# A change to a kernel

A Trainium2 kernel in raw Bass. Each change is traced through the code before it is run; then its result is given, and at the end why.

## The inputs

The reference program's inputs, by name, type and shape:

~~~text
L0_attn_tokens: float32 [1, 2048, 128]
L0_attn_wq: float32 [8, 128, 64]
L0_attn_wk: float32 [8, 128, 64]
L0_attn_wv: float32 [8, 128, 64]
L0_attn_wo: float32 [8, 64, 128]
L0_attn_w_lr: float32 [128, 2]
L0_attn_w_target: float32 [128, 128]
L0_attn_w_gates: float32 [128, 8]
L0_attn_rms_w: float32 [128]
L0_ffn_Wg: float32 [128, 16]
L0_ffn_W1: float32 [16, 128, 256]
L0_ffn_b1: float32 [16, 256]
L0_ffn_W11: float32 [16, 128, 256]
L0_ffn_b11: float32 [16, 256]
L0_ffn_W2: float32 [16, 256, 128]
L0_ffn_b2: float32 [16, 128]
L0_ffn_Ws1: float32 [128, 512]
L0_ffn_bs1: float32 [512]
L0_ffn_Ws11: float32 [128, 512]
L0_ffn_bs11: float32 [512]
L0_ffn_Ws2: float32 [512, 128]
L0_ffn_bs2: float32 [128]
~~~

## The kernel

This version passes the check below. Parts that the changes do not touch are left out, as marked.

~~~python
import concourse.bass as bass
from concourse import mybir
from contextlib import ExitStack
def attention_moe_layer(nc, tokens, wq, wk, wv, wo, w_gates, rms_w, Wg, W1, b1, W11, b11, W2, b2,
                        Ws1, bs1, Ws11, bs11, Ws2, bs2, out):
    f32, f32r, bf16 = mybir.dt.float32, mybir.dt.float32r, mybir.dt.bfloat16
    i32, u32 = mybir.dt.int32, mybir.dt.uint32
    ALU, ACT, X = mybir.AluOpType, mybir.ActivationFunctionType, mybir.AxisListType.X
    P = 128
    N, D = tokens.shape[1], tokens.shape[2]
    HEADS, DH = wq.shape[0], wq.shape[2]
    E, H = W1.shape[0], W1.shape[2]
    HS = Ws1.shape[1]
    NT = N // P
    PAIRS = HEADS // 2
    BANK = 512
    BT = BANK // P
    NC = N // BANK
    TOPK = 2
    UP = 2 * H
    HB = H // P
    SB = HS // P
    SLOT_TILES = TOPK * N // P + E
    SLOTS = SLOT_TILES * P
    ROUND = 4
    ROUNDS = SLOT_TILES // ROUND + 1
    IDS = 8
    RMS_EPS = 2.0 ** -23
    LN_EPS = 1e-5
    SCALE = DH ** -0.5
    MASKED = -1e30
    ORDER = list(range(0, NT, 2)) + list(reversed(range(1, NT, 2)))
    chunks = [[(c, min(BANK, (t + 1) * P - c * BANK)) for c in range(t // BT + 1)] for t in ORDER]
    QK_FILLS = 4 * NC
    V_FILLS = NC
    GROUPS = 2 * sum(len(c) for c in chunks)
    FILLS = QK_FILLS + V_FILLS + GROUPS
    RING = 4
    first = {}
    for s in range(NT):
        for h in range(2):
            first[s, h] = 2 * sum(len(c) for c in chunks[:s]) + h * len(chunks[s])
    def first_fill(s, h):
        return QK_FILLS + V_FILLS + first[s, h]
    def group_end(s, h):
        return first[s, h] + len(chunks[s])
    def step_units(s):
        units = []
        if s < NT:
            units += [("scores", s, h, c, w) for h in range(2) for c, w in chunks[s]]
        stages = [units]
        if 1 <= s <= NT:
            stages.append([("turn", s - 1, h, c, w) for h in range(2) for c, w in chunks[s - 1]])
        if 2 <= s < NT + 2:
            stages.append([("times_v", s - 2, 0, c, w) for c, w in chunks[s - 2]])
        if s >= 3:
            stages.append([("times_wo", s - 3, 0, 0, 0)])
        return spread(stages)
    def spread(stages):
        placed = [((i + 0.5) / len(u), k, x) for k, u in enumerate(stages) for i, x in enumerate(u)]
        return [x for _, _, x in sorted(placed, key=lambda y: y[:2])]
    STEPS = [x for s in range(NT) for x in step_units(s)]
    DRAIN = [step_units(s) for s in range(NT, NT + 3)]
    PROJECT = [("project", n, 0, 0, 0) for n in range(QK_FILLS + V_FILLS)]
    share = -(-QK_FILLS // len(DRAIN))
    DRAIN_PROJECT = [x for k, u in enumerate(DRAIN)
                     for x in spread([u, PROJECT[:QK_FILLS][k * share:(k + 1) * share]])] + PROJECT[QK_FILLS:]
    DRAIN = [x for u in DRAIN for x in u]
    ctx = ExitStack()
    with ctx:
        def sb(name, shape, dt, stack=ctx):
            return stack.enter_context(nc.sbuf_tensor(name, shape, dt))
        def sem(name):
            return ctx.enter_context(nc.semaphore(name))
        x_acc = sb("x_acc", [P, NT, D], f32)
        ws_up = sb("ws_up", [P, 2, HS], f32)
        ws_down = sb("ws_down", [P, SB, D], f32)
        wq_sb = sb("wq_sb", [P, HEADS, DH], f32)
        wk_sb = sb("wk_sb", [P, HEADS, DH], f32)
# ... lines 80 to 97 left out
        ones_b = sb("ones_b", [P, P], bf16)
        tri_b = sb("tri_b", [P, P], bf16)
        attn = ExitStack()
        tT = sb("tT", [P, N], f32, attn)
        q_hl = [sb(f"q_hl{h}", [P, N], f32r, attn) for h in range(2)]
        k_h = [sb(f"k_h{h}", [P, N], f32r, attn) for h in range(2)]
        k_l = [sb(f"k_l{h}", [P, N], f32r, attn) for h in range(2)]
        v_sb = sb("v_sb", [P, NT, P], f32, attn)
        probs = [[sb(f"probs{b}{h}", [P, N], f32, attn) for h in range(2)] for b in range(2)]
        xn = probs[0][0][:, :].rearrange("p (n d) -> p n d", d=D)
        probsT = [[sb(f"probsT{b}{h}", [P, NT, P], f32, attn) for h in range(2)] for b in range(2)]
        wqk_d = sb("wqk_d", [P, 4, 2, DH], f32, attn)
        wo_p = sb("wo_p", [P, D], f32, attn)
        outT = [[sb(f"outT{b}{h}", [P, P], f32, attn) for h in range(2)] for b in range(2)]
        gate1 = sb("gate1", [P, NT, HEADS], f32, attn)
        cmax = sb("cmax", [P, 2, NC], f32, attn)
        nmax = sb("nmax", [P, 2 * NT], f32, attn)
        rsum = sb("rsum", [P, 2 * NT], f32, attn)
        rden = sb("rden", [P, 2, 2], f32, attn)
# ... lines 117 to 128 left out
        routed = sb("routed", [P, NT * E], bf16, moe)
        rank = sb("rank", [P, NT, E], f32, moe)
        before = sb("before", [P, NT + 1, E], f32, moe)
# ... lines 132 to 149 left out
        rows = sb("rows", [P, TOPK, NT, D + 1], f32, moe)
# ... lines 151 to 157 left out
        y_sb = sb("y_sb", [P, 2, D], f32, moe)
        yg = sb("yg", [P, TOPK, NT, D], f32, moe)
        moe.close()
        x_sorted = nc.dram_tensor("x_sorted", (SLOTS, D + 1), f32, kind="Internal").ap()
        y_rows = nc.dram_tensor("y_rows", (TOPK * N + SLOTS, D), f32, kind="Internal").ap()
        def bank(name):
            return ctx.enter_context(nc.psum_tensor(name, [P, BANK], f32))
        ps_s = [bank(f"ps_s{i}") for i in range(RING)]
        ps_t = [bank(f"ps_t{i}") for i in range(2)]
        ps_pv = bank("ps_pv")
        ps_wo = bank("ps_wo")
        x_in, w_in, wo_in, gw_in = sem("x_in"), sem("w_in"), sem("wo_in"), sem("gw_in")
        moe_in, shw_in, bias_in, brow_in = sem("moe_in"), sem("shw_in"), sem("bias_in"), sem("brow_in")
        out_done = sem("out_done")
        zero_set, zfill, consts, ident_set = sem("zero_set"), sem("zfill"), sem("consts"), sem("ident_set")
        pool_step = sem("pool_step")
        dve_step, act_step = sem("dve_step"), sem("act_step")
        bias_split = sem("bias_split")
        ms_ready, std_ready, xn_ready, xnT_ready, tT_ready = (sem(n) for n in (
            "ms_ready", "std_ready", "xn_ready", "xnT_ready", "tT_ready"))
        z_ready, ez_ready, gate_ready = sem("z_ready"), sem("ez_ready"), sem("gate_ready")
        pair_w, pair_wo = sem("pair_w"), sem("pair_wo")
        fill, freed, high = sem("fill"), sem("freed"), sem("high")
        row_max, exp_done = sem("row_max"), sem("exp_done")
        turned, moved0, moved1 = sem("turned"), sem("moved0"), sem("moved1")
        pv_done, out_ready, wo_done, acc_done = sem("pv_done"), sem("out_ready"), sem("wo_done"), sem("acc_done")
        loop_step = sem("loop_step")
        var_ready, ln_std, x1_ready = sem("var_ready"), sem("ln_std"), sem("x1_ready")
        x1T_psum, x1T_ready = sem("x1T_psum"), sem("x1T_ready")
        lg_psum, lg_ready, gexp = sem("lg_psum"), sem("lg_ready"), sem("gexp")
        routed_ready, count_psum, slots_ready, expert_ready = (sem(n) for n in (
            "routed_ready", "count_psum", "slots_ready", "expert_ready"))
# ... lines 190 to 198 left out
        hidT_psum, hidT_ready, down_e, y_ready = (sem(n) for n in (
            "hidT_psum", "hidT_ready", "down_e", "y_ready"))
        fin_var, fin_std, fin_ready = sem("fin_var"), sem("fin_std"), sem("fin_ready")
        def loaded(n, b):
            return (n + (2 - b)) * 8
        def expert_slots(engine, slot):
            slot(0, -1, up=False, turn_hidden=False, down=False)
            slot(0, 0, turn_hidden=False, down=False)
            slot(0, 1, down=False)
            slot(0, 2)
            slot(0, 3)
            with engine.Fori(1, ROUNDS - 2) as r:
                for j in range(ROUND):
                    slot(r, j)
            slot(ROUNDS - 2, 0)
            slot(ROUNDS - 2, 1)
            slot(ROUNDS - 2, 2)
            slot(ROUNDS - 2, 3, turn_next=False)
            slot(ROUNDS - 1, 0, up=False, turn_next=False)
            slot(ROUNDS - 1, 1, up=False, turn_next=False, turn_hidden=False)
        ONE = 1
        block = ctx.enter_context(nc.Block())
        @block.sync
        def _(sp):
            for s in (wo_done, pv_done, turned, freed, moved0, moved1, out_ready, acc_done):
                sp.sem_inc(s, ONE)
            sp.dma_start(x_acc[:, :, :], tokens[0].rearrange("(n p) d -> p n d", p=P)).then_inc(x_in, 16)
            sp.dma_start(rmsw[:, :], rms_w.rearrange("(p a) -> p a", a=1)).then_inc(gw_in, 16)
            sp.dma_start(wgate_sb[:, :], w_gates).then_inc(gw_in, 16)
            sp.dma_start(wr_sb[:, :], Wg).then_inc(gw_in, 16)
            sp.dma_start(wq_sb[:, :, :], wq.rearrange("h d e -> d h e")).then_inc(w_in, 16)
            sp.dma_start(wk_sb[:, :, :], wk.rearrange("h d e -> d h e")).then_inc(w_in, 16)
            sp.dma_start(wv_sb[:, :].rearrange("d (h e) -> d h e", h=HEADS),
                         wv.rearrange("h d e -> d h e")).then_inc(w_in, 16)
# ... lines 233 to 237 left out
                sp.dma_start(bs_col[:, 0, :], bs1.rearrange("(m p) -> p m", p=P)).then_inc(shw_in, 16)
                sp.dma_start(bs_col[:, 1, :], bs11.rearrange("(m p) -> p m", p=P)).then_inc(shw_in, 16)
            sp.dma_start(bs2_all[:, :], bs2.rearrange("(a d) -> a d", a=1).to_broadcast([P, D])).then_inc(shw_in, 16)
            sp.dma_start(ws_up[:, 0, :], Ws1).then_inc(shw_in, 16)
            sp.dma_start(ws_up[:, 1, :], Ws11).then_inc(shw_in, 16)
            sp.dma_start(ws_down[:, :, :], Ws2.rearrange("(m p) d -> p m d", p=P)).then_inc(shw_in, 16)
            sp.wait_ge(zero_set, 2)
            view = x_sorted.rearrange("(g n p) d -> g p n d", p=P, n=BT)
            for g in range(SLOT_TILES // BT):
                sp.dma_start(view[g, :, :, 0:D], zeros[:, :].rearrange("p (n d) -> p n d", d=D)).then_inc(zfill, 16)
            with nc.allow_non_contiguous_dma("one number of each row, 24 KB"):
                sp.dma_start(x_sorted.rearrange("(n p) d -> p n d", p=P)[:, :, D].bitcast(i32),
                             empty_row[:, :]).then_inc(zfill, 16)
            sp.wait_ge(bias_split, 1)
            for k in range(3):
                sp.dma_start(bias_rows[k:k + 1, :].rearrange("a (e n) -> a e n", e=E),
                             bias_s[:, k, :]).then_inc(brow_in, 16)
            sp.wait_ge(acc_done, ONE + PAIRS * NT)
            sp.dma_start(w_up[:, :, 0:H], W1.rearrange("e d h -> d e h")).then_inc(moe_in, 16)
            sp.dma_start(w_up[:, :, H:], W11.rearrange("e d h -> d e h")).then_inc(moe_in, 16)
# ... lines 258 to 261 left out
            with sp.Fori(1, SLOT_TILES // 2) as i:
                for b in range(2):
                    sp.wait_ge(xgT_psum, i * 2 + (b - 1))
                    sp.wait_ge(row_noted, i * 2 + (b - 1))
                    sp.dma_start(xg[:, b, :], x_sorted[bass.ds(i * (2 * P) + b * P, P), :]).then_inc(xg_in[b], 16)
            for b in range(2):
                sp.wait_ge(y_out[b], 16 * (SLOT_TILES // 2))
# ... lines 269 to 279 left out
        def _(pool):
            nc.gpsimd.memset(ident[:, :], 0.0).then_inc(pool_step, 1)
            nc.gpsimd.memset(mask_b[:, :], 0.0).then_inc(pool_step, 1)
            nc.gpsimd.memset(tri_b[:, :], 1.0).then_inc(pool_step, 1)
            nc.gpsimd.memset(ones_b[:, :], 1.0).then_inc(consts, 1)
            nc.gpsimd.memset(ones3[:, :], 1.0).then_inc(consts, 1)
            nc.gpsimd.memset(zeros[:, :], 0.0).then_inc(zero_set, 1)
            for b in range(2):
                for h in range(2):
                    nc.gpsimd.memset(outT[b][h][:, :], 0.0).then_inc(consts, 1)
            nc.gpsimd.memset(ident_b[:, :], 0.0).then_inc(pool_step, 1)
            nc.gpsimd.iota(empty_row[:, :], pattern=[[P, SLOT_TILES]], base=TOPK * N,
                           channel_multiplier=1).then_inc(zero_set, 1)
# ... lines 293 to 298 left out
                                    fill=MASKED, base=0, pattern=[[-1, P]], channel_multiplier=1).then_inc(consts, 1)
            nc.gpsimd.affine_select(out=tri_b[:, :], in_=tri_b[:, :], compare_op=ALU.is_gt, fill=0.0,
                                    base=0, pattern=[[1, P]], channel_multiplier=-1).then_inc(consts, 1)
            pool.wait_ge(w_in, 48)
            pool.wait_ge(wo_in, 16)
            def project_weights(p):
                for n, w in enumerate((wq_sb, wk_sb)):
                    for a in range(2):
                        nc.gpsimd.tensor_copy(wqk_d[:, 2 * n:2 * n + 2, a, :],
                                              w[:, bass.ds(p * 2, 2), :]).then_inc(pair_w, 1)
            def out_weights(p):
                nc.gpsimd.tensor_copy(wo_p[:, :], wo_sb[:, bass.ds(p, 1), :]
                                      .rearrange("d a e -> d (a e)")).then_inc(pair_wo, 1)
            project_weights(0)
            out_weights(0)
            with pool.Fori(1, PAIRS) as p:
                pool.wait_ge(fill, (p - 1) * FILLS + QK_FILLS)
                project_weights(p)
                pool.wait_ge(wo_done, p * NT + ONE)
                out_weights(p)
            pool.wait_ge(acc_done, ONE + PAIRS * NT)
            nc.gpsimd.iota(ie[:, :, :], pattern=[[0, NT], [1, E]], base=0, channel_multiplier=0,
                           allow_small_or_imprecise_dtypes=True).then_inc(pool_step, 1)
            nc.gpsimd.iota(it[:, :, :, :], pattern=[[ROUND, ROUNDS], [1, IDS], [0, E]], base=-2, channel_multiplier=0,
                           allow_small_or_imprecise_dtypes=True).then_inc(pool_step, 1)
            nc.gpsimd.iota(rows[:, :, :, D].bitcast(i32), pattern=[[N, TOPK], [P, NT]], base=0,
                           channel_multiplier=1).then_inc(pool_step, 1)
# ... lines 326 to 334 left out
            def send(n, b):
                pool.wait_ge(row_noted, n + 1)
                nc.gpsimd.tensor_copy(row_now[:, b:b + 1], row_all[:, bass.ds(n, 1)]).then_inc(row_set, 1)
                pool.wait_ge(row_set, n + 1)
                pool.wait_ge(y_ready, n + 1)
                pool.sem_inc(sent, 1)
                nc.gpsimd.indirect_dma_start(
                    out=y_rows, out_offset=bass.IndirectOffsetOnAxis(ap=row_now[:, b:b + 1], axis=0),
                    in_=y_sb[:, b, :], in_offset=None).then_inc(y_out[b], 16)
            for b in range(2):
                send(b, b)
# ... lines 346 to 350 left out
        def _(act):
# ... lines 352 to 354 left out
            nc.scalar.activation(gate1[:, :, :].rearrange("p n h -> p (n h)"), ps_t[0][:, 0:NT * HEADS], ACT.Exp,
                                 scale=-1.0).then_inc(ez_ready, 1)
            def project(p, n):
                if n < QK_FILLS:
                    w, c = n // NC, n % NC
                    act.wait_ge(fill, p * FILLS + (n + 1))
                    dst = q_hl[w] if w < 2 else k_h[w - 2]
                    nc.scalar.activation(dst[:, c * BANK:(c + 1) * BANK], ps_s[n % RING][:, :],
                                         ACT.Copy).then_inc(high, 1)
            for _, n, *_ in PROJECT:
                project(0, n)
            with act.Fori(0, PAIRS) as p:
                def exps(s, h):
                    w = (ORDER[s] + 1) * P
                    row = slice(2 * s + h, 2 * s + h + 1)
                    act.wait_ge(row_max, p * (2 * NT) + (2 * s + h + 1))
                    nc.scalar.activation(probs[s % 2][h][:, 0:w], probs[s % 2][h][:, 0:w], ACT.Exp,
                                         bias=nmax[:, row], scale=SCALE,
                                         accum_out=rsum[:, row]).then_inc(exp_done, 1)
                def move(s, h, c, w):
                    g = first[s, h] + c
                    if g % 2 == 0:
                        if s >= 2:
                            act.wait_ge(pv_done, p * NT + (ONE + s - 1))
                        act.wait_ge(turned, p * GROUPS + (ONE + g + 1))
                        nc.scalar.activation(
                            probsT[s % 2][h][:, c * BT:c * BT + w // P, :].rearrange("p n i -> p (n i)"),
                            ps_t[0][:, 0:w], ACT.Copy).then_inc(moved0, 1)
                def unload(s):
                    act.wait_ge(pv_done, p * NT + (ONE + s + 1))
                    act.wait_ge(wo_done, p * NT + (ONE + max(s - 1, 0)))
                    for h in range(2):
                        rows = slice(h * DH, (h + 1) * DH)
                        nc.scalar.activation(outT[s % 2][h][rows, :], ps_pv[rows, 0:P], ACT.Copy).then_inc(out_ready, 1)
                def run(units):
                    for stage, s, h, c, w in units:
                        if stage == "project":
                            project((p + 1).with_bounds(max_val=PAIRS - 1), s)
                        elif stage == "scores" and (c, w) == chunks[s][-1]:
                            exps(s, h)
                        elif stage == "turn":
                            move(s, h, c, w)
                        elif stage == "times_v" and (c, w) == chunks[s][-1]:
                            unload(s)
# ... lines 399 to 405 left out
            act.wait_ge(x1_ready, NT)
            nc.scalar.activation(rows[:, 1, :, 0:D], rows[:, 0, :, 0:D], ACT.Copy).then_inc(rows_ready, 1)
            act.wait_ge(gexp, 1)
            nc.scalar.activation(gat[:, 1, :], gat[:, 0, :], ACT.Exp).then_inc(gexp, 1)
# ... lines 410 to 418 left out
            def expert_slot(r, j, up=True, turn_next=True, turn_hidden=True, down=True):
                n, b, o = r * ROUND + j, j % 2, 1 - j % 2
                if up:
                    act.wait_ge(up_e, n + 1)
                    nc.scalar.activation(sil[:, b, :], ps_s[b][:, 0:H], ACT.Silu).then_inc(sil_e, 1)
                if turn_next:
                    act.wait_ge(xgT_psum, n + 2)
                    nc.scalar.activation(xgT[:, o, :], ps_t[o][:, 0:P], ACT.Copy).then_inc(xgT_ready, 1)
                if down:
                    if not isinstance(n, int) or n >= 4:
                        act.wait_ge(y_out[b], loaded(n - 4, b))
                    act.wait_ge(down_e, n - 1)
                    nc.scalar.activation(y_sb[:, b, :], (ps_pv, ps_wo)[b][:, 0:D], ACT.Copy).then_inc(y_ready, 1)
            expert_slots(act, expert_slot)
            for c in range(NC):
                cols = slice(c * BT, (c + 1) * BT)
                act.wait_ge(fin_var, c + 1)
                nc.scalar.activation(rstd[:, 0, cols], rstd[:, 1, cols], ACT.Sqrt).then_inc(fin_std, 1)
        @block.vector
        def _(dve):
            steps = [0]
            def link(ins):
                steps[0] += 1
                ins.then_inc(dve_step, 1)
                dve.wait_ge(dve_step, steps[0])
            dve.wait_ge(x_in, 16)
            for t in range(NT):
                ins = nc.vector.tensor_tensor_reduce(out=xn[:, t, :], in0=x_acc[:, t, :], in1=x_acc[:, t, :],
                                                     scale=1.0 / D, scalar=RMS_EPS, op0=ALU.mult, op1=ALU.add,
                                                     accum_out=stat[:, 0, t:t + 1])
            ins.then_inc(ms_ready, 1)
            dve.wait_ge(bias_in, 48)
            link(nc.vector.tensor_copy(bias_s[:, 0, :], bias_e[:, :]))
# ... lines 452 to 465 left out
            dve.wait_ge(ez_ready, 1)
            nc.vector.tensor_scalar(gate1[:, :, :], gate1[:, :, :], 1.0, None, ALU.add).then_inc(gate_ready, 1)
            dve.wait_ge(gate_ready, 1)
            dve.wait_ge(consts, 8)
            def project(p, n):
                w, c = n // NC, n % NC
                cols = slice(c * BANK, (c + 1) * BANK)
                if n >= QK_FILLS:
                    dve.wait_ge(fill, p * FILLS + (n + 1))
                    dve.wait_ge(pv_done, p * NT + ONE)
                    ins = nc.vector.tensor_copy(v_sb[:, c * BT:(c + 1) * BT, :].rearrange("p n e -> p (n e)"),
                                                ps_s[n % RING][:, :])
                else:
                    dve.wait_ge(high, p * QK_FILLS + (n + 1))
                    if w < 2:
                        ins = nc.vector.tensor_tensor(q_hl[w][DH:, cols], ps_s[n % RING][DH:, :],
                                                      q_hl[w][DH:, cols].bitcast(f32), ALU.subtract)
                    else:
                        ins = nc.vector.tensor_tensor(k_l[w - 2][:, cols], ps_s[n % RING][:, :],
                                                      k_h[w - 2][:, cols].bitcast(f32), ALU.subtract)
                ins.then_inc(freed, 1)
            for _, n, *_ in PROJECT:
                project(0, n)
            LINKS = 5 * NT
            with dve.Fori(0, PAIRS) as p:
                count = [0]
                def link_in(ins):
                    count[0] += 1
                    ins.then_inc(loop_step, 1)
                    dve.wait_ge(loop_step, p * LINKS + count[0])
                def scores(s, h, c, w):
                    n = first_fill(s, h) + c
                    if c == 0 and s >= 2:
                        dve.wait_ge(turned, p * GROUPS + (ONE + group_end(s - 2, h)))
                    dve.wait_ge(fill, p * FILLS + (n + 1))
                    nc.vector.tensor_scalar(
                        probs[s % 2][h][:, c * BANK:c * BANK + w], ps_s[n % RING][:, 0:w], 1.0, None,
                        ALU.mult, ALU.max, accum_out=cmax[:, h, c:c + 1]).then_inc(freed, 1)
                    if c == len(chunks[s]) - 1:
                        row = slice(2 * s + h, 2 * s + h + 1)
                        dve.wait_ge(freed, p * FILLS + (ONE + n + 1))
                        link_in(nc.vector.tensor_reduce(nmax[:, row], cmax[:, h, 0:c + 1], X, ALU.max, negate=True))
                        nc.vector.tensor_scalar(nmax[:, row], nmax[:, row], SCALE, None, ALU.mult).then_inc(row_max, 1)
                def move(s, h, c, w):
                    g = first[s, h] + c
                    if g % 2 == 1:
                        if s >= 2:
                            dve.wait_ge(pv_done, p * NT + (ONE + s - 1))
                        dve.wait_ge(turned, p * GROUPS + (ONE + g + 1))
                        nc.vector.tensor_copy(
                            probsT[s % 2][h][:, c * BT:c * BT + w // P, :].rearrange("p n i -> p (n i)"),
                            ps_t[1][:, 0:w]).then_inc(moved1, 1)
                def add(s):
                    t = ORDER[s]
                    dve.wait_ge(exp_done, p * (2 * NT) + (2 * s + 2))
                    r = rden[:, s % 2, :]
                    link_in(nc.vector.tensor_tensor(r, rsum[:, 2 * s:2 * s + 2],
                                                    gate1[:, t, bass.ds(p * 2, 2)], ALU.mult))
                    link_in(nc.vector.reciprocal(r, r))
                    dve.wait_ge(wo_done, p * NT + (ONE + s + 1))
                    link_in(nc.vector.scalar_tensor_tensor(
                        out=x_acc[:, t, :], in0=ps_wo[:, 0:D], scalar=rden[:, s % 2, 0:1], in1=x_acc[:, t, :],
                        op0=ALU.mult, op1=ALU.add))
                    nc.vector.scalar_tensor_tensor(
                        out=x_acc[:, t, :], in0=ps_wo[:, D:2 * D], scalar=rden[:, s % 2, 1:2], in1=x_acc[:, t, :],
                        op0=ALU.mult, op1=ALU.add).then_inc(acc_done, 1)
                def run(units):
                    for stage, s, h, c, w in units:
                        if stage == "project":
                            project((p + 1).with_bounds(max_val=PAIRS - 1), s)
                        elif stage == "scores":
                            scores(s, h, c, w)
                        elif stage == "turn":
                            move(s, h, c, w)
                        elif stage == "times_wo":
                            add(s)
# ... lines 542 to 550 left out
            def statistics(src, tiles):
                for t in tiles:
                    ins = nc.vector.bn_stats(bn[:, t, :], src(t))
                link(ins)
                for t in tiles:
                    ins = nc.vector.bn_aggr(mv[:, t, :], bn[:, t, :])
                link(ins)
# ... lines 558 to 565 left out
            for c in range(NC):
                dve.wait_ge(x1T_psum, c + 1)
                nc.vector.tensor_copy(xT[:, c * BANK:(c + 1) * BANK], ps_s[c][:, :]).then_inc(x1T_ready, 1)
            dve.wait_ge(lg_psum, 1)
            link(nc.vector.tensor_copy(logits[:, :, :].rearrange("p n e -> p (n e)"), ps_t[0][:, 0:NT * E]))
# ... lines 571 to 584 left out
            nc.vector.tensor_tensor(routed[:, :].rearrange("p (n e) -> p n e", e=E), hot[:, 0], hot[:, 1],
                                    ALU.add).then_inc(routed_ready, 1)
            nc.vector.tensor_tensor(gat[:, 0, :], top8[:, :, 1], top8[:, :, 0], ALU.subtract).then_inc(gexp, 1)
            dve.wait_ge(count_psum, 1)
            link(nc.vector.tensor_copy(rank[:, :, :].rearrange("p n e -> p (n e)"), ps_t[1][:, 0:NT * E]))
            link(nc.vector.memset(before[:, 0, :], 0.0))
            for t in range(NT):
                link(nc.vector.tensor_tensor(before[:, t + 1, :], before[:, t, :],
                                             ps_pv[:, t * E:(t + 1) * E], ALU.add))
            link(nc.vector.tensor_scalar(tiles_a[:, :], before[:, NT, :], float(P - 1), None, ALU.add))
            link(nc.vector.tensor_copy(cnt_i[:, :], tiles_a[:, :]))
            link(nc.vector.tensor_scalar(cnt_i[:, :], cnt_i[:, :], P.bit_length() - 1, None,
                                         ALU.logical_shift_right))
            link(nc.vector.tensor_copy(tiles_n[:, :], cnt_i[:, :]))
            link(nc.vector.tensor_copy(tiles_a[:, :], tiles_n[:, :]))
# ... lines 600 to 626 left out
            def shared_add(c):
                dve.wait_ge(down_s, c + 1)
                sh = shared[:, c * BT:(c + 1) * BT, :].rearrange("p n d -> p (n d)")
                nc.vector.tensor_tensor(sh, ps_t[c % 2][:, :], sh, ALU.add).then_inc(shared_done, 1)
# ... lines 631 to 642 left out
            def expert_slot(r, j, up=True, turn_next=True, turn_hidden=True, down=True):
                n, b, o = r * ROUND + j, j % 2, 1 - j % 2
                if turn_hidden:
                    dve.wait_ge(hidT_psum, n)
                    nc.vector.tensor_copy(hidT[:, o, :], ps_s[2 + o][:, 0:H]).then_inc(hidT_ready, 1)
                if turn_next:
                    dve.wait_ge(xg_in[o], loaded(n + 1, o))
                    nc.vector.tensor_copy(row_all[:, bass.ds(n + 1, 1)],
                                          xg[:, o, D:D + 1].bitcast(i32)).then_inc(row_noted, 1)
                if up:
                    dve.wait_ge(sil_e, n + 1)
                    nc.vector.tensor_tensor(hid[:, b, :], ps_s[b][:, H:UP], sil[:, b, :], ALU.mult).then_inc(hid_e, 1)
# ... lines 655 to 673 left out
        def _(pe):
            def turn(dst, src):
                return nc.tensor.transpose(dst, src, ident[:, :])
            pe.wait_ge(ident_set, 1)
            for c in range(NC):
                pe.wait_ge(xn_ready, BT * (c + 1))
                for j in range(BT):
                    mm = turn(ps_s[c][:, j * P:(j + 1) * P], xn[:, c * BT + j, :])
                mm.then_inc(xnT_ready, 1)
            pe.wait_ge(gw_in, 48)
            pe.wait_ge(tT_ready, NC)
            for t in range(NT):
                mm = nc.tensor.matmul(ps_t[0][:, t * HEADS:(t + 1) * HEADS], tT[:, t * P:(t + 1) * P],
                                      wgate_sb[:, :], start=True, stop=True)
            mm.then_inc(z_ready, 1)
            pe.wait_ge(w_in, 48)
            pe.wait_ge(consts, 8)
            pe.wait_ge(ident_set, 2)
            pe.wait_ge(ez_ready, 1)
            def free_bank(p, n):
                pe.wait_ge(freed, p * FILLS + (ONE + max(n - RING + 1, 0)))
            def project(p, n):
                w, c = n // NC, n % NC
                if n == 0:
                    pe.wait_ge(pair_w, p * 4 + 4)
                free_bank(p, n)
                if n < QK_FILLS:
                    mm = nc.tensor.matmul(ps_s[n % RING][:, :], wqk_d[:, w].rearrange("d a e -> d (a e)"),
                                          tT[:, c * BANK:(c + 1) * BANK], start=True, stop=True)
                else:
                    for j in range(BT):
                        t = c * BT + j
                        mm = nc.tensor.matmul(ps_s[n % RING][:, j * P:(j + 1) * P], tT[:, t * P:(t + 1) * P],
                                              wv_sb[:, bass.ds(p * P, P)], start=True, stop=True)
                mm.then_inc(fill, 1)
            for _, n, *_ in PROJECT:
                project(0, n)
            with pe.Fori(0, PAIRS) as p:
                def scores(s, h, c, w):
                    n = first_fill(s, h) + c
                    t = ORDER[s]
                    if s == 0 and h == 0:
                        pe.wait_ge(freed, p * FILLS + (ONE + QK_FILLS))
                    free_bank(p, n)
                    q = q_hl[h][:, t * P:(t + 1) * P]
                    nc.tensor.matmul(ps_s[n % RING][:, 0:w], q, k_h[h][:, c * BANK:c * BANK + w],
                                     start=True, stop=False)
                    if c == len(chunks[s]) - 1:
                        nc.tensor.matmul(ps_s[n % RING][:, w - P:w], ident_b[:, :], mask_b[:, :],
                                         start=False, stop=False, skip_group_check=True)
                    nc.tensor.matmul(ps_s[n % RING][:, 0:w], q, k_l[h][:, c * BANK:c * BANK + w],
                                     start=False, stop=True).then_inc(fill, 1)
                def turn_probs(s, h, c, w):
                    g = first[s, h] + c
                    if c == 0:
                        pe.wait_ge(exp_done, p * (2 * NT) + (2 * s + h + 1))
                    pe.wait_ge((moved0, moved1)[g % 2], p * (GROUPS // 2) + (ONE + g // 2))
                    for j in range(w // P):
                        at = c * BANK + j * P
                        mm = turn(ps_t[g % 2][:, j * P:(j + 1) * P], probs[s % 2][h][:, at:at + P])
                    mm.then_inc(turned, 1)
                def times_v(s, c, w):
                    t = ORDER[s]
                    if c == 0:
                        if s == 0:
                            pe.wait_ge(freed, p * FILLS + (ONE + QK_FILLS + V_FILLS))
                        done = group_end(s, 1)
                        pe.wait_ge(moved0, p * (GROUPS // 2) + (ONE + (done + 1) // 2))
                        pe.wait_ge(moved1, p * (GROUPS // 2) + (ONE + done // 2))
                        pe.wait_ge(out_ready, p * (2 * NT) + (ONE + 2 * s))
                    for j in range(c * BT, c * BT + w // P):
                        for h in range(2):
                            rows = slice(h * DH, (h + 1) * DH)
                            mm = nc.tensor.matmul(ps_pv[rows, 0:P], v_sb[:, j, rows], probsT[s % 2][h][:, j, :],
                                                  start=(j == 0), stop=(j == t))
                    if j == t:
                        mm.then_inc(pv_done, 1)
                def times_wo(s):
                    pe.wait_ge(out_ready, p * (2 * NT) + (ONE + 2 * s + 2))
                    if s == 0:
                        pe.wait_ge(pair_wo, p + 1)
                    pe.wait_ge(acc_done, p * NT + (ONE + s))
                    for h in range(2):
                        mm = nc.tensor.matmul(ps_wo[:, h * D:(h + 1) * D], outT[s % 2][h][:, :], wo_p[:, :],
                                              start=True, stop=True)
                    mm.then_inc(wo_done, 1)
                def run(units):
                    for stage, s, h, c, w in units:
                        if stage == "project":
                            project((p + 1).with_bounds(max_val=PAIRS - 1), s)
                        elif stage == "scores":
                            scores(s, h, c, w)
                        elif stage == "turn":
                            turn_probs(s, h, c, w)
                        elif stage == "times_v":
                            times_v(s, c, w)
                        else:
                            times_wo(s)
# ... lines 772 to 776 left out
            for c in range(NC):
                pe.wait_ge(x1_ready, BT * (c + 1))
                for j in range(BT):
                    mm = turn(ps_s[c][:, j * P:(j + 1) * P], rows[:, 0, c * BT + j, 0:D])
                mm.then_inc(x1T_psum, 1)
            pe.wait_ge(x1T_ready, NC)
            for t in range(NT):
                mm = nc.tensor.matmul(ps_t[0][:, t * E:(t + 1) * E], xT[:, t * P:(t + 1) * P], wr_sb[:, :],
                                      start=True, stop=True)
            mm.then_inc(lg_psum, 1)
            pe.wait_ge(routed_ready, 1)
            nc.tensor.matmul(ps_t[1][:, 0:NT * E], tri_b[:, :], routed[:, :], start=True, stop=True)
            nc.tensor.matmul(ps_pv[:, 0:NT * E], ones_b[:, :], routed[:, :], start=True, stop=True).then_inc(count_psum, 1)
            pe.wait_ge(shw_in, 16 * 6)
            def shared_down(c):
                pe.wait_ge(act_done, SB * (c + 1))
                if c >= 2:
                    pe.wait_ge(shared_done, c - 1)
                for j in range(BT):
                    for m in range(SB):
                        mm = nc.tensor.matmul(ps_t[c % 2][:, j * P:(j + 1) * P],
                                              act_s[:, c % 2, m, j * P:(j + 1) * P], ws_down[:, m, :],
                                              start=(m == 0), stop=(m == SB - 1))
                mm.then_inc(down_s, 1)
            pe.wait_ge(slots_ready, 1)
            for c in range(NC):
                for m in range(SB):
# ... lines 804 to 806 left out
                    for a in range(2):
                        mm = nc.tensor.matmul(ps_s[2 * (n % 2) + a][:, :], ws_up[:, a, m * P:(m + 1) * P],
                                              xT[:, c * BANK:(c + 1) * BANK], start=True, stop=True)
                    mm.then_inc(up_s, 1)
                if c >= 1:
                    shared_down(c - 1)
# ... lines 813 to 819 left out
            def load_experts(r):
                pe.load(regs, exp_i[0:1, bass.ds(r * IDS, IDS)])
            load_experts(0)
            def expert_slot(r, j, up=True, turn_next=True, turn_hidden=True, down=True):
# ... lines 824 to 827 left out
                if up:
# ... lines 829 to 834 left out
                    nc.tensor.matmul(ps_s[b][:, :], xgT[:, b, :],
                                     w_up[:, bass.ds(e, 1), :].rearrange("p a n -> p (a n)"),
                                     start=False, stop=True).then_inc(up_e, 1)
                    if j == 0:
                        load_experts(r + 1)
                if turn_hidden:
# ... lines 841 to 843 left out
                    for m in range(HB):
                        mm = turn(ps_s[2 + o][:, m * P:(m + 1) * P], hid[:, o, m * P:(m + 1) * P])
                    mm.then_inc(hidT_psum, 1)
                if turn_next:
                    pe.wait_ge(xg_in[o], loaded(n + 1, o))
                    if not isinstance(n, int) or n >= 1:
                        pe.wait_ge(xgT_ready, n)
                    turn(ps_t[o][:, 0:P], xg[:, o, 0:D]).then_inc(xgT_psum, 1)
                if down:
                    e = experts[j]
                    pe.wait_ge(hidT_ready, n - 1)
                    if not isinstance(n, int) or n >= 4:
                        pe.wait_ge(y_ready, n - 3)
                    y = (ps_pv, ps_wo)[b][:, 0:D]
                    nc.tensor.matmul(y, ones3[:, :], bias_rows[:, bass.ds(e * (UP + D) + UP, D)],
                                     start=True, stop=False)
                    for m in range(HB):
                        mm = nc.tensor.matmul(y, hidT[:, b, m * P:(m + 1) * P],
                                              w_down[:, bass.ds(e, 1), m, :].rearrange("p a n -> p (a n)"),
                                              start=False, stop=(m == HB - 1))
                    mm.then_inc(down_e, 1)
            expert_slots(pe, expert_slot)
_INS = ['L0_attn_tokens', 'L0_attn_wq', 'L0_attn_wk', 'L0_attn_wv', 'L0_attn_wo', 'L0_attn_w_gates', 'L0_attn_rms_w',
        'L0_ffn_Wg', 'L0_ffn_W1', 'L0_ffn_b1', 'L0_ffn_W11', 'L0_ffn_b11', 'L0_ffn_W2', 'L0_ffn_b2',
        'L0_ffn_Ws1', 'L0_ffn_bs1', 'L0_ffn_Ws11', 'L0_ffn_bs11', 'L0_ffn_Ws2', 'L0_ffn_bs2']
def kernel(**inputs):
# ... lines 870 to 875 left out
    for name in _INS:
# ... lines 877 to 879 left out
        aps[short] = nc.dram_tensor(f"in_{name}", a.shape, _mybir.dt.from_np(a.dtype), kind="ExternalInput").ap()
    aps["out"] = nc.dram_tensor("out_0", (1, 2048, 128), _mybir.dt.float32, kind="ExternalOutput").ap()
# ... lines 882 to 885 left out
~~~

## The check

Each version is built for the chip and then run in the instruction-level simulator with its race detector on. The run must end, and the outputs must be finite and agree with the reference within bounds. A version can fail by a data race, a semaphore race, a deadlock, NaN or inf, wrong values, a read of memory that it has not written, or a refusal by the build. The simulator fills memory that was never written with NaN and refuses most reads of bytes that still belong to an earlier tile.

## Change 1, to the kernel above

~~~diff
--- before.py
+++ after.py
@@ -31,7 +31,7 @@
     MASKED = -1e30
     ORDER = list(range(0, NT, 2)) + list(reversed(range(1, NT, 2)))
     chunks = [[(c, min(BANK, (t + 1) * P - c * BANK)) for c in range(t // BT + 1)] for t in ORDER]
-    QK_FILLS = 4 * NC
+    QK_FILLS = 2 * NC
     V_FILLS = NC
     GROUPS = 2 * sum(len(c) for c in chunks)
     FILLS = QK_FILLS + V_FILLS + GROUPS
@@ -106,7 +106,7 @@
         probs = [[sb(f"probs{b}{h}", [P, N], f32, attn) for h in range(2)] for b in range(2)]
         xn = probs[0][0][:, :].rearrange("p (n d) -> p n d", d=D)
         probsT = [[sb(f"probsT{b}{h}", [P, NT, P], f32, attn) for h in range(2)] for b in range(2)]
-        wqk_d = sb("wqk_d", [P, 4, 2, DH], f32, attn)
+        wkq_p = sb("wkq_p", [P, 2, P], f32, attn)
         wo_p = sb("wo_p", [P, D], f32, attn)
         outT = [[sb(f"outT{b}{h}", [P, P], f32, attn) for h in range(2)] for b in range(2)]
         gate1 = sb("gate1", [P, NT, HEADS], f32, attn)
@@ -164,8 +164,7 @@
             return ctx.enter_context(nc.psum_tensor(name, [P, BANK], f32))
         ps_s = [bank(f"ps_s{i}") for i in range(RING)]
         ps_t = [bank(f"ps_t{i}") for i in range(2)]
-        ps_pv = bank("ps_pv")
-        ps_wo = bank("ps_wo")
+        ps_o = [bank(f"ps_o{i}") for i in range(2)]
         x_in, w_in, wo_in, gw_in = sem("x_in"), sem("w_in"), sem("wo_in"), sem("gw_in")
         moe_in, shw_in, bias_in, brow_in = sem("moe_in"), sem("shw_in"), sem("bias_in"), sem("brow_in")
         out_done = sem("out_done")
@@ -176,7 +175,7 @@
         ms_ready, std_ready, xn_ready, xnT_ready, tT_ready = (sem(n) for n in (
             "ms_ready", "std_ready", "xn_ready", "xnT_ready", "tT_ready"))
         z_ready, ez_ready, gate_ready = sem("z_ready"), sem("ez_ready"), sem("gate_ready")
-        pair_w, pair_wo = sem("pair_w"), sem("pair_wo")
+        pair_w, pair_wo, k_twice = sem("pair_w"), sem("pair_wo"), sem("k_twice")
         fill, freed, high = sem("fill"), sem("freed"), sem("high")
         row_max, exp_done = sem("row_max"), sem("exp_done")
         turned, moved0, moved1 = sem("turned"), sem("moved0"), sem("moved1")
@@ -241,6 +240,17 @@
             sp.dma_start(ws_up[:, 0, :], Ws1).then_inc(shw_in, 16)
             sp.dma_start(ws_up[:, 1, :], Ws11).then_inc(shw_in, 16)
             sp.dma_start(ws_down[:, :, :], Ws2.rearrange("(m p) d -> p m d", p=P)).then_inc(shw_in, 16)
+            with sp.Fori(0, PAIRS) as p:
+                for c in range(NC):
+                    cols = slice(c * BANK, (c + 1) * BANK)
+                    sp.wait_ge(high, p * QK_FILLS + (c + 1))
+                    for h in range(2):
+                        rows, other = slice(h * DH, (h + 1) * DH), slice((1 - h) * DH, (2 - h) * DH)
+                        sp.dma_start(k_h[h][other, cols].bitcast(f32), k_h[h][rows, cols].bitcast(f32)).then_inc(k_twice, 16)
+                    sp.wait_ge(freed, p * FILLS + (ONE + c + 1))
+                    for h in range(2):
+                        rows, other = slice(h * DH, (h + 1) * DH), slice((1 - h) * DH, (2 - h) * DH)
+                        sp.dma_start(k_l[h][other, cols].bitcast(f32), k_l[h][rows, cols].bitcast(f32)).then_inc(k_twice, 16)
             sp.wait_ge(zero_set, 2)
             view = x_sorted.rearrange("(g n p) d -> g p n d", p=P, n=BT)
             for g in range(SLOT_TILES // BT):
@@ -302,10 +312,9 @@
             pool.wait_ge(w_in, 48)
             pool.wait_ge(wo_in, 16)
             def project_weights(p):
-                for n, w in enumerate((wq_sb, wk_sb)):
-                    for a in range(2):
-                        nc.gpsimd.tensor_copy(wqk_d[:, 2 * n:2 * n + 2, a, :],
-                                              w[:, bass.ds(p * 2, 2), :]).then_inc(pair_w, 1)
+                for n, w in enumerate((wk_sb, wq_sb)):
+                    nc.gpsimd.tensor_copy(wkq_p[:, n, :].rearrange("d (a e) -> d a e", a=2),
+                                          w[:, bass.ds(p * 2, 2), :]).then_inc(pair_w, 1)
             def out_weights(p):
                 nc.gpsimd.tensor_copy(wo_p[:, :], wo_sb[:, bass.ds(p, 1), :]
                                       .rearrange("d a e -> d (a e)")).then_inc(pair_wo, 1)
@@ -358,9 +367,11 @@
                 if n < QK_FILLS:
                     w, c = n // NC, n % NC
                     act.wait_ge(fill, p * FILLS + (n + 1))
-                    dst = q_hl[w] if w < 2 else k_h[w - 2]
-                    nc.scalar.activation(dst[:, c * BANK:(c + 1) * BANK], ps_s[n % RING][:, :],
-                                         ACT.Copy).then_inc(high, 1)
+                    for h in range(2):
+                        rows = slice(h * DH, (h + 1) * DH)
+                        ins = nc.scalar.activation((k_h, q_hl)[w][h][rows, c * BANK:(c + 1) * BANK],
+                                                   ps_s[n % RING][rows, :], ACT.Copy)
+                    ins.then_inc(high, 1)
             for _, n, *_ in PROJECT:
                 project(0, n)
             with act.Fori(0, PAIRS) as p:
@@ -385,7 +396,7 @@
                     act.wait_ge(wo_done, p * NT + (ONE + max(s - 1, 0)))
                     for h in range(2):
                         rows = slice(h * DH, (h + 1) * DH)
-                        nc.scalar.activation(outT[s % 2][h][rows, :], ps_pv[rows, 0:P], ACT.Copy).then_inc(out_ready, 1)
+                        nc.scalar.activation(outT[s % 2][h][rows, :], ps_o[s % 2][rows, 0:P], ACT.Copy).then_inc(out_ready, 1)
                 def run(units):
                     for stage, s, h, c, w in units:
                         if stage == "project":
@@ -428,7 +439,7 @@
                     if not isinstance(n, int) or n >= 4:
                         act.wait_ge(y_out[b], loaded(n - 4, b))
                     act.wait_ge(down_e, n - 1)
-                    nc.scalar.activation(y_sb[:, b, :], (ps_pv, ps_wo)[b][:, 0:D], ACT.Copy).then_inc(y_ready, 1)
+                    nc.scalar.activation(y_sb[:, b, :], ps_o[b][:, 0:D], ACT.Copy).then_inc(y_ready, 1)
             expert_slots(act, expert_slot)
             for c in range(NC):
                 cols = slice(c * BT, (c + 1) * BT)
@@ -477,12 +488,12 @@
                                                 ps_s[n % RING][:, :])
                 else:
                     dve.wait_ge(high, p * QK_FILLS + (n + 1))
-                    if w < 2:
-                        ins = nc.vector.tensor_tensor(q_hl[w][DH:, cols], ps_s[n % RING][DH:, :],
-                                                      q_hl[w][DH:, cols].bitcast(f32), ALU.subtract)
-                    else:
-                        ins = nc.vector.tensor_tensor(k_l[w - 2][:, cols], ps_s[n % RING][:, :],
-                                                      k_h[w - 2][:, cols].bitcast(f32), ALU.subtract)
+                    for h in range(2):
+                        rows = slice(h * DH, (h + 1) * DH)
+                        free = slice((1 - h) * DH, (2 - h) * DH)
+                        low = (k_l[h][rows, cols], q_hl[h][free, cols])[w]
+                        ins = nc.vector.tensor_tensor(low, ps_s[n % RING][rows, :],
+                                                      (k_h, q_hl)[w][h][rows, cols].bitcast(f32), ALU.subtract)
                 ins.then_inc(freed, 1)
             for _, n, *_ in PROJECT:
                 project(0, n)
@@ -524,10 +535,10 @@
                     link_in(nc.vector.reciprocal(r, r))
                     dve.wait_ge(wo_done, p * NT + (ONE + s + 1))
                     link_in(nc.vector.scalar_tensor_tensor(
-                        out=x_acc[:, t, :], in0=ps_wo[:, 0:D], scalar=rden[:, s % 2, 0:1], in1=x_acc[:, t, :],
+                        out=x_acc[:, t, :], in0=ps_o[s % 2][:, P:P + D], scalar=rden[:, s % 2, 0:1], in1=x_acc[:, t, :],
                         op0=ALU.mult, op1=ALU.add))
                     nc.vector.scalar_tensor_tensor(
-                        out=x_acc[:, t, :], in0=ps_wo[:, D:2 * D], scalar=rden[:, s % 2, 1:2], in1=x_acc[:, t, :],
+                        out=x_acc[:, t, :], in0=ps_o[s % 2][:, P + D:P + 2 * D], scalar=rden[:, s % 2, 1:2], in1=x_acc[:, t, :],
                         op0=ALU.mult, op1=ALU.add).then_inc(acc_done, 1)
                 def run(units):
                     for stage, s, h, c, w in units:
@@ -590,7 +601,7 @@
             link(nc.vector.memset(before[:, 0, :], 0.0))
             for t in range(NT):
                 link(nc.vector.tensor_tensor(before[:, t + 1, :], before[:, t, :],
-                                             ps_pv[:, t * E:(t + 1) * E], ALU.add))
+                                             ps_o[0][:, t * E:(t + 1) * E], ALU.add))
             link(nc.vector.tensor_scalar(tiles_a[:, :], before[:, NT, :], float(P - 1), None, ALU.add))
             link(nc.vector.tensor_copy(cnt_i[:, :], tiles_a[:, :]))
             link(nc.vector.tensor_scalar(cnt_i[:, :], cnt_i[:, :], P.bit_length() - 1, None,
@@ -695,10 +706,10 @@
             def project(p, n):
                 w, c = n // NC, n % NC
                 if n == 0:
-                    pe.wait_ge(pair_w, p * 4 + 4)
+                    pe.wait_ge(pair_w, p * 2 + 2)
                 free_bank(p, n)
                 if n < QK_FILLS:
-                    mm = nc.tensor.matmul(ps_s[n % RING][:, :], wqk_d[:, w].rearrange("d a e -> d (a e)"),
+                    mm = nc.tensor.matmul(ps_s[n % RING][:, :], wkq_p[:, w, :],
                                           tT[:, c * BANK:(c + 1) * BANK], start=True, stop=True)
                 else:
                     for j in range(BT):
@@ -714,6 +725,7 @@
                     t = ORDER[s]
                     if s == 0 and h == 0:
                         pe.wait_ge(freed, p * FILLS + (ONE + QK_FILLS))
+                        pe.wait_ge(k_twice, p * (64 * NC) + 64 * NC)
                     free_bank(p, n)
                     q = q_hl[h][:, t * P:(t + 1) * P]
                     nc.tensor.matmul(ps_s[n % RING][:, 0:w], q, k_h[h][:, c * BANK:c * BANK + w],
@@ -740,11 +752,11 @@
                         done = group_end(s, 1)
                         pe.wait_ge(moved0, p * (GROUPS // 2) + (ONE + (done + 1) // 2))
                         pe.wait_ge(moved1, p * (GROUPS // 2) + (ONE + done // 2))
-                        pe.wait_ge(out_ready, p * (2 * NT) + (ONE + 2 * s))
+                        pe.wait_ge(acc_done, p * NT + (ONE + max(s - 1, 0)))
                     for j in range(c * BT, c * BT + w // P):
                         for h in range(2):
                             rows = slice(h * DH, (h + 1) * DH)
-                            mm = nc.tensor.matmul(ps_pv[rows, 0:P], v_sb[:, j, rows], probsT[s % 2][h][:, j, :],
+                            mm = nc.tensor.matmul(ps_o[s % 2][rows, 0:P], v_sb[:, j, rows], probsT[s % 2][h][:, j, :],
                                                   start=(j == 0), stop=(j == t))
                     if j == t:
                         mm.then_inc(pv_done, 1)
@@ -752,9 +764,8 @@
                     pe.wait_ge(out_ready, p * (2 * NT) + (ONE + 2 * s + 2))
                     if s == 0:
                         pe.wait_ge(pair_wo, p + 1)
-                    pe.wait_ge(acc_done, p * NT + (ONE + s))
                     for h in range(2):
-                        mm = nc.tensor.matmul(ps_wo[:, h * D:(h + 1) * D], outT[s % 2][h][:, :], wo_p[:, :],
+                        mm = nc.tensor.matmul(ps_o[s % 2][:, P + h * D:P + (h + 1) * D], outT[s % 2][h][:, :], wo_p[:, :],
                                               start=True, stop=True)
                     mm.then_inc(wo_done, 1)
                 def run(units):
@@ -786,7 +797,7 @@
             mm.then_inc(lg_psum, 1)
             pe.wait_ge(routed_ready, 1)
             nc.tensor.matmul(ps_t[1][:, 0:NT * E], tri_b[:, :], routed[:, :], start=True, stop=True)
-            nc.tensor.matmul(ps_pv[:, 0:NT * E], ones_b[:, :], routed[:, :], start=True, stop=True).then_inc(count_psum, 1)
+            nc.tensor.matmul(ps_o[0][:, 0:NT * E], ones_b[:, :], routed[:, :], start=True, stop=True).then_inc(count_psum, 1)
             pe.wait_ge(shw_in, 16 * 6)
             def shared_down(c):
                 pe.wait_ge(act_done, SB * (c + 1))
@@ -854,7 +865,7 @@
                     pe.wait_ge(hidT_ready, n - 1)
                     if not isinstance(n, int) or n >= 4:
                         pe.wait_ge(y_ready, n - 3)
-                    y = (ps_pv, ps_wo)[b][:, 0:D]
+                    y = ps_o[b][:, 0:D]
                     nc.tensor.matmul(y, ones3[:, :], bias_rows[:, bass.ds(e * (UP + D) + UP, D)],
                                      start=True, stop=False)
                     for m in range(HB):
~~~

### Trace

1. The diff, in order.
- `QK_FILLS` 4*NC to 2*NC, which also changes `FILLS`, `first_fill`, `PROJECT` and `share`.
- `wqk_d` replaced by `wkq_p` [P,2,P] f32.
- Banks `ps_pv`, `ps_wo` replaced by `ps_o[0..1]`.
- New semaphore `k_twice`.
- SP: a `Fori` over pairs with DMAs that copy halves of `k_h` and `k_l`.
- Pool: two copies per pair into `wkq_p`.
- ACT `project`: two half-partition copies. `unload` and the expert copy read `ps_o`.
- DVE `project`: two half subtractions, with q's low part crossing halves. `add` and the `before` sums read `ps_o`.
- PE: `pair_w` wait, operand `wkq_p`, `k_twice` wait, `times_v` wait changed, `times_wo` wait removed. Count and expert outputs go to `ps_o`.

2. Constants. The output has N=2048, D=128, so NT=16, NC=4, and DH=64 since two heads fill P. QK_FILLS=8, V_FILLS=4. The chunk counts sum to 4*(1+2+3+4)=40, so GROUPS=80 and FILLS=92. `share` = ceil(8/3)=3, giving drain slices 3, 3, 2: all eight units are placed, then the four V units. `freed` per pair: 12 + 80 = 92. `high` per pair: 8. Ring index: first score fill is n=12, bank 0; at n=0 of the next pair `free_bank` waits for (p+1)*92+ONE, so all banks are drained.

3. Pool and PE weights. `wkq_p[:, 0]` holds k and `wkq_p[:, 1]` q, two heads side by side. `pair_w` grows by 2 per pair and PE waits for `p * 2 + 2`: 2, 4, and so on. The overwrite for pair p waits `fill >= (p-1)*92+8`, which is after all eight readers of `wkq_p`. Shapes match: [P,2,64] to [P,2,64]. The buffer is 1024 bytes against 2048, so space shrinks.

4. Do the operands still give the full product? The matmul yields head h in partitions h*64..h*64+63. ACT writes `k_h[h][rows]` for w=0 and `q_hl[h][rows]` for w=1. DVE writes `k_l[h][rows]`, and for q writes the remainder to `q_hl[h][free]`. For h=0, q is [high; low]; for h=1, [low; high]. `k_h[h]` and `k_l[h]` hold the same 64 rows in both halves after the DMAs. Contraction over 128 gives (qh+ql)·kh, then (qh+ql)·kl. The order of halves does not matter. All 128 partitions of each are written before scores.

5. Is the DVE operand form legal? Inputs are `ps_s[rows]` in PSUM and the high part in SBUF, both at partition 0 or 64; the output starts at 64 or 0. Only one PSUM input, and only one SBUF input, so the two-quadrant hang described by the Trainium skill's VectorE page cannot arise. That page treats the output's start quadrant as separate from the inputs'. The shift is a whole number of quadrants, 64 partitions each side.

6. SP DMAs. For c=0, p=0: wait `high >= 1`, incremented by ACT's second copy of n=0; ACT is strict FIFO, so both halves are behind it. Two `k_h` DMAs follow. Then `freed >= 2` (ONE from SP plus DVE's n=0), then two `k_l` DMAs. Middle: p=1, c=2 waits `high >= 11` and `freed >= 92+4=96`, the third project of that pair. Last c=3: `high >= p*8+4`. The increments cover k only, as k is projected first. Both sides are bitcast to f32, so there is no cast, as needed on an HWDGE queue. Source and destination partitions are disjoint.

7. `k_twice`: 4 chunks * 4 DMAs * 16 = 256 = 64*NC. PE waits 256p+256. Could pair p+1's DMAs fill pair p's count? They need `high` of p+1, which needs `fill` of p+1, which PE issues after the wait. So the total of 256p+256 is reached only with every DMA landed; the shared-semaphore warning on the DMA page concerns partial counts, and none is waited on.

8. Overwrite hazards on k and q. Does a DMA of pair p+1 write `k_h[other]` under a score matmul of pair p? The chain is scores(p), PE project (matmuls finish in order), `fill`, ACT, `high`, SP. ACT rewriting `k_h[rows]` under pair p's DMA read: PE passed `k_twice` before issuing that `fill`. DVE rewriting `k_l[rows]` has the same chain through `high`. Successive DMAs to the same bytes are ordered likewise.

9. SP blocked in the loop. Everything attention needs, `x_in`, `w_in`, `gw_in`, is issued before it. The zero fill, `brow_in` and expert weights now come after the last pair's k. The printed uses, dispatch and experts, follow attention. Lines 233 to 237 and the waits on `zfill` are partly unprinted. The last pair's projections come from the previous pair's drain, so the loop ends. The delay only adds orderings before those DMAs and removes none after.

10. PSUM `ps_o`. Columns 0:128 hold p·v and 128:384 the wo product, within 512. Does `times_wo`'s `start=True` clear a half-done p·v group? Step u holds `times_v(u-2)` and `times_wo(u-3)`: opposite parities, different banks. `times_wo(s)` enters bank s%2 only after `times_v(s)` has stopped.

11. Collisions in bank s%2. `times_v(s)` waits `acc_done >= p*16+ONE+max(s-1,0)`: for s=2, one add, namely add(0); s=15, fourteen, adds 0..13. So DVE has left the bank. ACT's `unload(s-2)` ended before, since PE waited `out_ready` in `times_wo(s-2)`. For s=0 and 1 of pair p+1 the wait covers all earlier adds, including add(15) in bank 1. `times_wo(s)` waits `out_ready` 2s+2 beyond ONE, so ACT is out. `add(s)` waits `wo_done`. Between them PE touches only the other bank.

12. Removed waits. `out_ready` ONE+2s in `times_v` protected the one p·v bank; unload(s-1) now reads the other. `acc_done` ONE+s in `times_wo` protected the one wo bank; add(s-2) is covered by step 11. `outT` remains guarded by `wo_done`. Could the new wait cycle? PE at step s+2 needs add(s-2), DVE step s+1, whose needs PE issued by step s+1. No cycle.

13. Later users: count goes to `ps_o[0]` after attention and is read before experts, as before under the old name; expert y alternates `ps_o[b]` with the same `y_ready`, `down_e` waits. Lines left out of `expert_slot` are not guessed at.

14. Is a DMA-written f32r operand acceptable to the build? The bytes are copies of values that ACT and DVE already rounded, so values hold. The Trainium skill does not say that the producer must be a rounding instruction; a residual risk.

15. Weighing: no fault follows from the printed lines. The riskiest new access is the DMA copy of `k_h` halves; `pe.wait_ge(k_twice, p * (64 * NC) + 64 * NC)` orders the scores after it, and SP's wait on `high` orders it after ACT's writes and the previous pair's scores. The forecast is a pass, with the f32r bitcast as the remaining doubt.

Verdict before the run: it passes the check (chance of passing: 80 in 100).

### Result

The version passed the check.

## Why change 1 passed

A near version failed with a data race:

~~~text
PsumBankConflict: PSUM bank conflict (core 0): PE WRITE(ps_pv) and the earlier Activation READ(ps_pv) both use PSUM bank 6, partitions 0-31, and nothing orders them: the earlier instruction is Activation instruction #26 and engine PE is only synchronized with Activation instructions through #25.
Prior Instruction I-505 : ACT Activation wait:S[wo_done]>=R[Activation_tmp_502] out=[dt.float32@outT00_set:[[128, 64], [1, 128]]] in=[dt.float32@ps_pv_set:[[512, 64], [1, 128]], 0, 1, 0] func=ActivationFunctionType.Copy  update:S[out_ready]++1
[cut]
~~~

From that version to this one (the hunks that bear on the fault; 4 others are left out):

~~~diff
--- before.py
+++ after.py
@@ -165,6 +165,5 @@
         ps_s = [bank(f"ps_s{i}") for i in range(RING)]
         ps_t = [bank(f"ps_t{i}") for i in range(2)]
-        ps_pv = bank("ps_pv")
-        ps_wo = bank("ps_wo")
+        ps_o = [bank(f"ps_o{i}") for i in range(2)]
         x_in, w_in, wo_in, gw_in = sem("x_in"), sem("w_in"), sem("wo_in"), sem("gw_in")
         moe_in, shw_in, bias_in, brow_in = sem("moe_in"), sem("shw_in"), sem("bias_in"), sem("brow_in")
@@ -398,5 +397,5 @@
                     for h in range(2):
                         rows = slice(h * DH, (h + 1) * DH)
-                        nc.scalar.activation(outT[s % 2][h][rows, :], ps_pv[rows, (s % 2) * P:(s % 2 + 1) * P], ACT.Copy).then_inc(out_ready, 1)
+                        nc.scalar.activation(outT[s % 2][h][rows, :], ps_o[s % 2][rows, 0:P], ACT.Copy).then_inc(out_ready, 1)
                 def run(units):
                     for stage, s, h, c, w in units:
@@ -537,8 +536,8 @@
                     dve.wait_ge(wo_done, p * NT + (ONE + s + 1))
                     link_in(nc.vector.scalar_tensor_tensor(
-                        out=x_acc[:, t, :], in0=ps_wo[:, 0:D], scalar=rden[:, s % 2, 0:1], in1=x_acc[:, t, :],
+                        out=x_acc[:, t, :], in0=ps_o[s % 2][:, P:P + D], scalar=rden[:, s % 2, 0:1], in1=x_acc[:, t, :],
                         op0=ALU.mult, op1=ALU.add))
                     nc.vector.scalar_tensor_tensor(
-                        out=x_acc[:, t, :], in0=ps_wo[:, D:2 * D], scalar=rden[:, s % 2, 1:2], in1=x_acc[:, t, :],
+                        out=x_acc[:, t, :], in0=ps_o[s % 2][:, P + D:P + 2 * D], scalar=rden[:, s % 2, 1:2], in1=x_acc[:, t, :],
                         op0=ALU.mult, op1=ALU.add).then_inc(acc_done, 1)
                 def run(units):
@@ -754,9 +753,9 @@
                         pe.wait_ge(moved0, p * (GROUPS // 2) + (ONE + (done + 1) // 2))
                         pe.wait_ge(moved1, p * (GROUPS // 2) + (ONE + done // 2))
-                        pe.wait_ge(out_ready, p * (2 * NT) + (ONE + max(2 * s - 2, 0)))
+                        pe.wait_ge(acc_done, p * NT + (ONE + max(s - 1, 0)))
                     for j in range(c * BT, c * BT + w // P):
                         for h in range(2):
                             rows = slice(h * DH, (h + 1) * DH)
-                            mm = nc.tensor.matmul(ps_pv[rows, (s % 2) * P:(s % 2 + 1) * P], v_sb[:, j, rows], probsT[s % 2][h][:, j, :],
+                            mm = nc.tensor.matmul(ps_o[s % 2][rows, 0:P], v_sb[:, j, rows], probsT[s % 2][h][:, j, :],
                                                   start=(j == 0), stop=(j == t))
                     if j == t:
@@ -766,7 +765,6 @@
                     if s == 0:
                         pe.wait_ge(pair_wo, p + 1)
-                    pe.wait_ge(acc_done, p * NT + (ONE + s))
                     for h in range(2):
-                        mm = nc.tensor.matmul(ps_wo[:, h * D:(h + 1) * D], outT[s % 2][h][:, :], wo_p[:, :],
+                        mm = nc.tensor.matmul(ps_o[s % 2][:, P + h * D:P + (h + 1) * D], outT[s % 2][h][:, :], wo_p[:, :],
                                               start=True, stop=True)
                     mm.then_inc(wo_done, 1)
~~~

The likeliest break was PE writing a p·v bank while ACT still unloads the previous tile from it. Here `ps_o[s % 2]` puts neighbouring tiles in different banks, so `times_v(s)` never meets `unload(s-1)`. It reuses the bank of tile s-2, and `pe.wait_ge(acc_done, p * NT + (ONE + max(s - 1, 0)))` requires adds 0..s-2. The earlier `unload(s-2)` was already awaited in `times_wo(s-2)` through `out_ready` ONE+2(s-2)+2.

The near version kept both tiles in `ps_pv`, in separate 128-column ranges of one bank. Its wait, ONE+`max(2 * s - 2, 0)`, covers only unloads 0..s-2. The message shows ACT reading `ps_pv` into `outT00` while PE writes bank 6, partitions 0-31. The PE instruction is cut, so the pair is likely `unload(s-1)`, h=0, against `times_v(s)`. The original kernel's wait of ONE+2*s covered `unload(s-1)`.

The deciding rule, that ordering is needed per bank × quadrant even for disjoint columns, is in the Trainium skill's PSUM page, and the message agrees. The `times_wo` `acc_done` wait could go because `times_wo(s)` follows `times_v(s)`, which already waited for add(s-2), the last DVE reader of that bank.

On a chip. No chip run of this version is shown, and a pass in the simulator leaves that open.

The trace in hindsight. The forecast was right. Steps 10 to 12 decided it: opposite parities, adds 0..s-2 before bank reuse, and unload(s-1) in the other bank. Their counts recompute, as do 92 fills, 256 `k_twice` increments and the waits 11 and 96. Step 9 is false in "Everything attention needs, `x_in`, `w_in`, `gw_in`": Pool also waits `wo_in` 16, and DVE waits `bias_in` 48 before its projections. The DMAs behind those two are not printed, so that neither is issued behind the new SP loop rested on left-out lines; the ended run settles it. Step 14's doubt about f32r operands written by a bitcast DMA is settled for this build and simulator only.

To carry over. When a change lets one tile's matmul overlap the unload of the previous tile, check that the two use different PSUM banks, or different quadrants, since separate columns of a bank do not suffice. Then count that the relaxed wait covers every earlier reader of the bank being reused.
